# Re-timing the per-step schedule of layer norms and transposes across the four engines' loop bodies

A Trainium2 kernel in raw Bass, reviewed for correctness before it was run.

## The reference

~~~python
import numpy as np
import jax
import jax.numpy as jnp
def _softmax(x, axis=-1):
    return jax.nn.softmax(x, axis=axis)
def _gelu(x):
    return jax.nn.gelu(x, approximate=True)
def _silu(x):
    return jax.nn.silu(x)
def _sigmoid(x):
    return jax.nn.sigmoid(x)
def _layernorm(x, axis=-1, eps=1e-05):
    m = jnp.mean(x, axis=axis, keepdims=True)
    v = jnp.var(x, axis=axis, keepdims=True)
    return (x - m) / jnp.sqrt(v + eps)
def _scatter_add(tgt, idx, src, axis=0):
    return tgt.at[idx].add(src)
def _segment_sum(src, seg, n):
    return jax.ops.segment_sum(src, seg, n)
kernel_name = 'mk_sandwich_d1_jaxref_r8_f753cc'
def setup_inputs(seed: int=0):
    np.random.seed(seed)
    _w = jnp.asarray
    def _L0_attn_setup():
        import jax, jax.numpy as jnp
        import numpy as np
        B, T, IN_DIM, EMB = (8, 256, 128, 128)
        NEG_INF = -1e+30
        key = jax.random.key(seed)
        ks = jax.random.split(key, 7)
        s = 1.0 / np.sqrt(IN_DIM)
        return {'x': jax.random.normal(ks[0], (B, T, IN_DIM), dtype=jnp.float32), 'Wq': jax.random.normal(ks[1], (IN_DIM, EMB), dtype=jnp.float32) * s, 'bq': jax.random.normal(ks[2], (EMB,), dtype=jnp.float32) * 0.01, 'Wk': jax.random.normal(ks[3], (IN_DIM, EMB), dtype=jnp.float32) * s, 'bk': jax.random.normal(ks[4], (EMB,), dtype=jnp.float32) * 0.01, 'Wv': jax.random.normal(ks[5], (IN_DIM, EMB), dtype=jnp.float32) * s, 'bv': jax.random.normal(ks[6], (EMB,), dtype=jnp.float32) * 0.01}
    _L0_attn_in = _L0_attn_setup()
    def _L0_ffn_setup():
        import jax, jax.numpy as jnp
        import numpy as np
        HIDDEN = 128
        N_EXPERTS = 8
        TOP_K = 2
        INTER = 176
        N_SHARED = 2
        SCALE = 1.0
        key = jax.random.key(seed)
        ks = jax.random.split(key, 9)
        s_h = 1.0 / np.sqrt(HIDDEN)
        s_i = 1.0 / np.sqrt(INTER)
        x = jax.random.normal(ks[0], (2, 256, HIDDEN), dtype=jnp.float32)
        gate_w = jax.random.uniform(ks[1], (N_EXPERTS, HIDDEN), jnp.float32, -s_h, s_h)
        wg = jax.random.uniform(ks[2], (N_EXPERTS, HIDDEN, INTER), jnp.float32, -s_h, s_h)
        wu = jax.random.uniform(ks[3], (N_EXPERTS, HIDDEN, INTER), jnp.float32, -s_h, s_h)
        wd = jax.random.uniform(ks[4], (N_EXPERTS, INTER, HIDDEN), jnp.float32, -s_i, s_i)
        si = INTER * N_SHARED
        s_si = 1.0 / np.sqrt(si)
        swg = jax.random.uniform(ks[5], (HIDDEN, si), jnp.float32, -s_h, s_h)
        swu = jax.random.uniform(ks[6], (HIDDEN, si), jnp.float32, -s_h, s_h)
        swd = jax.random.uniform(ks[7], (si, HIDDEN), jnp.float32, -s_si, s_si)
        return {'x': x, 'gate_w': gate_w, 'wg': wg, 'wu': wu, 'wd': wd, 'swg': swg, 'swu': swu, 'swd': swd}
    _L0_ffn_in = _L0_ffn_setup()
    _d = {'L0_attn_x': _L0_attn_in['x'], 'L0_attn_Wq': _L0_attn_in['Wq'], 'L0_attn_bq': _L0_attn_in['bq'], 'L0_attn_Wk': _L0_attn_in['Wk'], 'L0_attn_bk': _L0_attn_in['bk'], 'L0_attn_Wv': _L0_attn_in['Wv'], 'L0_attn_bv': _L0_attn_in['bv'], 'L0_ffn_gate_w': _L0_ffn_in['gate_w'], 'L0_ffn_wg': _L0_ffn_in['wg'], 'L0_ffn_wu': _L0_ffn_in['wu'], 'L0_ffn_wd': _L0_ffn_in['wd'], 'L0_ffn_swg': _L0_ffn_in['swg'], 'L0_ffn_swu': _L0_ffn_in['swu'], 'L0_ffn_swd': _L0_ffn_in['swd']}
    _x0 = _d['L0_attn_x']
    _d['L0_attn_x'] = jax.random.normal(jax.random.fold_in(jax.random.key(seed), 1), (4, 1024, 128), dtype=_x0.dtype)
    del _x0
    return _d
def reference(L0_attn_x, L0_attn_Wq, L0_attn_bq, L0_attn_Wk, L0_attn_bk, L0_attn_Wv, L0_attn_bv, L0_ffn_gate_w, L0_ffn_wg, L0_ffn_wu, L0_ffn_wd, L0_ffn_swg, L0_ffn_swu, L0_ffn_swd):
    def _L0_attn_ref(x, Wq, bq, Wk, bk, Wv, bv):
        import jax, jax.numpy as jnp
        import numpy as np
        B, T, IN_DIM, EMB = (8, 256, 128, 128)
        NEG_INF = -1e+30
        q = x @ Wq + bq
        k = x @ Wk + bk
        v = x @ Wv + bv
        scale = jnp.asarray(EMB, x.dtype) ** 0.5
        scores = jnp.einsum('btd,bsd->bts', q, k) / scale
        Tq = scores.shape[-2]
        causal = jnp.tril(jnp.ones((Tq, Tq), dtype=bool))
        scores = jnp.where(causal, scores, jnp.asarray(NEG_INF, scores.dtype))
        m = jnp.max(scores, axis=(-2, -1), keepdims=True)
        e = jnp.exp(scores - m)
        w = e / jnp.sum(e, axis=(-2, -1), keepdims=True)
        return jnp.einsum('bts,bsd->btd', w, v)
    def _L0_ffn_ref(x, gate_w, wg, wu, wd, swg, swu, swd):
        import jax, jax.numpy as jnp
        import numpy as np
        HIDDEN = 128
        N_EXPERTS = 8
        TOP_K = 2
        INTER = 176
        N_SHARED = 2
        SCALE = 1.0
        B, S, H = x.shape
        xf = x.reshape(-1, H)
        T = xf.shape[0]
        logits = xf.astype(jnp.float32) @ gate_w.astype(jnp.float32).T
        scores = jax.nn.softmax(logits, axis=-1)
        topw, topi = jax.lax.top_k(scores, TOP_K)
        denom = topw.sum(axis=-1, keepdims=True) + 1e-20
        topw = topw / denom * SCALE
        wdense = jnp.zeros((T, N_EXPERTS), jnp.float32).at[jnp.arange(T)[:, None], topi].set(topw)
        hg = jnp.einsum('th,ehi->eti', xf, wg)
        hu = jnp.einsum('th,ehi->eti', xf, wu)
        eo = jnp.einsum('eti,eih->eth', jax.nn.silu(hg) * hu, wd)
        y = jnp.einsum('te,eth->th', wdense, eo)
        shared = jax.nn.silu(xf @ swg) * (xf @ swu) @ swd
        return (y + shared).reshape(B, S, H)
    x = L0_attn_x
    x = x + _layernorm(_L0_attn_ref(_layernorm(x, axis=-1), L0_attn_Wq, L0_attn_bq, L0_attn_Wk, L0_attn_bk, L0_attn_Wv, L0_attn_bv), axis=-1)
    x = x + _layernorm(_L0_ffn_ref(_layernorm(x, axis=-1), L0_ffn_gate_w, L0_ffn_wg, L0_ffn_wu, L0_ffn_wd, L0_ffn_swg, L0_ffn_swu, L0_ffn_swd), axis=-1)
    return x
_drawn_inputs = setup_inputs
def setup_inputs(seed=0):
    import zlib
    import numpy as np
    out = dict(_drawn_inputs(seed))
    spreads = {}
    factors = {'L0_attn_bq': 23.945, 'L0_attn_bk': 32.13, 'L0_attn_bv': 2.696}
    for name, (base, spread) in spreads.items():
        noise = np.random.default_rng([zlib.crc32(name.encode()), seed]).standard_normal(out[name].shape)
        drawn = base * np.exp(spread * noise) if base else spread * noise
        out[name] = jnp.asarray(drawn.astype(out[name].dtype))
    for name, factor in factors.items():
        out[name] = (out[name] * factor).astype(out[name].dtype)
    return out
~~~

## The kernel before

This version passed the check below.

Parts that the change does not touch are left out, as marked.

~~~python
from contextlib import ExitStack
import numpy as np
import concourse.bass as bass
from concourse import mybir
P = 128
NB, T, D = 4, 1024, 128
NT = T // P
HALF = 512
NH = T // HALF
TPH = HALF // P
NE, I, NS = 8, 176, 2
ROUTED, SHARED = NE * I, NS * I
FF = ROUTED + SHARED
NR = ROUTED // P
NC = -(-FF // P)
LASTC = FF - (NC - 1) * P
STEPS = NH * NC
ROUTED_STEPS = NH * NR
LAG_W, LAG_H, LAG_D = 1, 2, 4
SCORES_AT = 6
RING = 4
EPS = 1e-5
SCALE = float(D) ** -0.5
NEG = -1e30
UNITS = [(h, j) for h in range(NH) for j in range(TPH * (h + 1))]
NU = len(UNITS)
UNIT_COL = [max(0, P * j - HALF * h) for h, j in UNITS]
UNIT_AT = [sum(HALF - c for c in UNIT_COL[:u]) for u in range(NU)]
E_COLS = sum(HALF - c for c in UNIT_COL)
# ... lines 30 to 32 left out
ALU = mybir.AluOpType
ACT = mybir.ActivationFunctionType
AX = mybir.AxisListType
# ... lines 36 to 41 left out
def sandwich(nc, x, Wq, bq, Wk, bk, Wv, bv, gate_w, wg, wu, wd, swg, swu, swd, out):
    ctx = ExitStack()
    with ctx:
        def sb(name, shape, dt=F32):
            return ctx.enter_context(nc.sbuf_tensor(name, shape, dt))
        def sem(name):
            return ctx.enter_context(nc.semaphore(name))
# ... lines 49 to 72 left out
        X = sb("X", [P, NB, NT, P])
        Y = sb("Y", [P, NT, P])
        YT_h, YT_l = sb("YT_h", [P, T], F32R), sb("YT_l", [P, T], F32R)
        KK_h, KK_l = sb("KK_h", [P, T], F32R), sb("KK_l", [P, T], F32R)
        V = sb("V", [P, NT, P])
        VP = sb("VP", [P, NU, P])
        E = sb("E", [P, E_COLS])
        OT = sb("OT", [P, T])
# ... lines 81 to 96 left out
        ez = sb("ez", [P, 1])
        scratch = sb("scratch", [P, 1])
        gmax = sb("gmax", [P, NT])
        lg = sb("lg", [P, NT, NE])
# ... lines 101 to 113 left out
        S = ring[:, 0:2, :]
        TU = ring[:, 2:4, :]
        H = ring[:, 4:4 + RING, :]
        WS = sb("WS", [P, 2, HALF])
        Wg_s, Wu_s = work[:, 0:FF], work[:, FF:2 * FF]
        H_h, H_l = sb("H_h", [P, RING, HALF], F32R), sb("H_l", [P, RING, HALF], F32R)
        OF = sb("OF", [P, HALF])
# ... lines 121 to 124 left out
        FX = sb("FX", [P, TPH, P])
        def bank(name):
            return ctx.enter_context(nc.psum_tensor(name, [P, HALF], F32))
        SC = [bank("SC0"), bank("SC1")]
        GB, UB = [bank("GB0"), bank("GB1")], [bank("UB0"), bank("UB1")]
        WB, DB = bank("WB"), bank("DB")
        def score_banks(b):
            return 6 if isinstance(b, int) and b == 0 else 2
        def score_bank(b, u):
            return (SC + GB + UB)[u % score_banks(b)]
        x_loaded = sem("x_loaded")
        small_loaded = sem("small_loaded")
        wg_loaded = sem("wg_loaded")
# ... lines 138 to 146 left out
        wd_split = sem("wd_split")
        var1 = sem("var1")
        pow1 = sem("pow1")
        y_ready = sem("y_ready")
# ... lines 151 to 179 left out
        pow3 = sem("pow3")
        y2_ready = sem("y2_ready")
        y2T_ps = sem("y2T_ps")
        y2hi = sem("y2hi")
# ... lines 184 to 223 left out
        def _(sp):
            xt = x.rearrange("b (t p) d -> b p t d", p=P)
            ot = out.rearrange("b (g t p) d -> b g p t d", g=NH, p=P)
            sp.dma_start(X[:, 0, :, :], xt[0]).then_inc(x_loaded, 16)
            sp.dma_start(Wqk_s[:, 0, :], Wq).then_inc(small_loaded, 16)
            sp.dma_start(Wqk_s[:, 1, :], Wk).then_inc(small_loaded, 16)
# ... lines 230 to 248 left out
            sp.dma_start(Wd_s[0:LASTC, NC - 1, :], swd[full * P:SHARED, :]).then_inc(wd_loaded, 16)
            for b in range(1, NB):
                sp.wait_ge(x_loaded, 16 * b)
                sp.dma_start(X[:, b, :, :], xt[b]).then_inc(x_loaded, 16)
            for b in range(NB):
                for g in range(NH):
                    sp.wait_ge(out_ready, NH * b + g + 1)
                    sp.dma_start(ot[b, g], X[:, b, g * TPH:(g + 1) * TPH, :]).then_inc(out_stored, 16)
            sp.wait_ge(out_stored, 16 * NB * NH)
        @block.gpsimd
        def _(pool):
# ... lines 260 to 275 left out
            def pow_ln1(b, h):
                half = slice(h * TPH, (h + 1) * TPH)
                pool.wait_ge(var1, NH * b + h + 1)
                power(rs[:, half], ve[:, half], TPH).then_inc(pow1, 1)
            def pow_attention(b, h):
# ... lines 281 to 308 left out
            def split(hi, lo, src):
                step(nc.gpsimd.tensor_copy(hi, src))
                return nc.gpsimd.tensor_tensor(lo, src, hi.bitcast(F32), ALU.subtract)
            pool.wait_ge(wg_loaded, 32)
            split(Wg_h[:, :], Wg_l[:, :], Wg_s[:, :]).then_inc(wgu_split, 1)
            pool.wait_ge(wu_loaded, 32)
            split(Wu_h[:, :], Wu_l[:, :], Wu_s[:, :]).then_inc(wgu_split, 1)
            pow_attention(0, 0)
            pow_ln2(0, 0)
            pow_attention(0, 1)
            pow_ln2(0, 1)
            pow_ln1(1, 0)
            pow_ln1(1, 1)
            key_products(1, 0)
            key_products(1, 1)
            pool.wait_ge(wd_loaded, 48)
            split(Wd_h[:, 0:NC - 1, :], Wd_l[:, 0:NC - 1, :], Wd_s[:, 0:NC - 1, :])
            split(Wd_h[0:LASTC, NC - 1, :], Wd_l[0:LASTC, NC - 1, :], Wd_s[0:LASTC, NC - 1, :]
                  ).then_inc(wd_split, 1)
            def lower(f, k, first):
                r = rows(k % NC)
                pool.wait_ge(h_ready, f * STEPS + k + 1)
                pool.wait_ge(hi_ready, f * STEPS + k + 1)
                if k >= RING or not first:
                    pool.wait_ge(d_ps, f * STEPS + k + 1 - RING)
                q = k % RING
                nc.gpsimd.tensor_tensor(H_l[0:r, q, :], H[0:r, q, :], H_h[0:r, q, :].bitcast(F32),
                                        ALU.subtract).then_inc(lo_ready, 1)
            def ffn_pow(f, g):
                pool.wait_ge(var4, NH * f + g + 1)
                power(frs[:, :], fve[:, :], TPH).then_inc(pow4, 1)
            def body(b, first, last=False):
                f = b - 1
                for k in range(STEPS):
                    if k >= LAG_H:
                        lower(f, k - LAG_H, first)
                    elif not first:
                        lower(f - 1, STEPS + k - LAG_H, False)
                    if k == 16 and not first:
                        ffn_pow(f - 1, 1)
                    if k == 21:
                        ffn_pow(f, 0)
                    if last:
                        continue
                    if k == 12:
                        pow_attention(b, 0)
                    if k == 13:
                        pow_ln2(b, 0)
                    if k == 14:
                        pow_attention(b, 1)
                    if k == 15:
                        pow_ln2(b, 1)
                    if k == 20:
                        pow_ln1(b + 1, 0)
                        pow_ln1(b + 1, 1)
                    if k == 24:
                        key_products(b + 1, 0)
                    if k == 25:
                        key_products(b + 1, 1)
            body(1, True)
            with pool.Fori(2, NB) as b:
                body(b, False)
            body(NB, False, last=True)
            for k in range(STEPS - LAG_H, STEPS):
                lower(NB - 1, k, False)
            ffn_pow(NB - 1, 1)
        @block.tensor
        def _(pe):
            pe.wait_ge(consts, 1)
            pe.wait_ge(small_loaded, 16 * 7)
            nc.tensor.transpose(SC[0][:, 0:P], Wqk_s[:, 0, :], ident[:, :])
            nc.tensor.transpose(SC[0][:, P:2 * P], Wqk_s[:, 1, :], ident[:, :])
            nc.tensor.transpose(SC[0][:, 2 * P:2 * P + NE], gw_s[:, :], ident[0:NE, 0:NE]
                                ).then_inc(prep_ps, 1)
            pe.wait_ge(prep_act, 1)
            nc.tensor.matmul(SC[1][:, 0:P], WqkT[:, 1, :], WqkT[:, 0, :], start=True, stop=True)
            nc.tensor.matmul(SC[1][:, P:P + 1], WqkT[:, 0, :], bqk[:, 1:2], start=True, stop=True)
            nc.tensor.matmul(SC[1][:, P + 1:P + 2], bq_rep[:, :], bqk[:, 1:2], start=True, stop=True)
            nc.tensor.matmul(SC[1][:, 2 * P:3 * P], bq_rep[:, :], WqkT[:, 1, :], start=True, stop=True
                             ).then_inc(prep_ps, 1)
            def transposes(dst, src):
                for t in range(TPH):
                    last = nc.tensor.transpose(dst[:, t * P:(t + 1) * P], src(t), ident[:, :])
                return last
            def yT(b, h, alone=False):
                if h == 0 and not alone:
                    pe.wait_ge(lg_ready, b)
                if h == 1 and not alone:
                    pe.wait_ge(wT_ready, NH * (b - 1) + 1)
                pe.wait_ge(y_ready, NH * b + h + 1)
                transposes(SC[h], lambda t: Y[:, h * TPH + t, :]).then_inc(yT_ps, 1)
            def keys(b, h):
                c = slice(h * HALF, (h + 1) * HALF)
                pe.wait_ge(ylo, NH * b + h + 1)
# ... lines 403 to 409 left out
            def scores(b, u, alone=False):
                h, j = UNITS[u]
                c0 = UNIT_COL[u]
                if u == 0 and alone:
                    pe.wait_ge(v_ev, 1)
                elif u == 0:
# ... lines 416 to 459 left out
            def y2T(b, h, alone=False):
                if h == 1 and not alone:
                    pe.wait_ge(f_centred, NH * (b - 1))
                pe.wait_ge(y2_ready, NH * b + h + 1)
                transposes(SC[h], lambda t: Y[:, h * TPH + t, :]).then_inc(y2T_ps, 1)
            def gate(b):
# ... lines 466 to 471 left out
            def weightsT(b, h, alone=False, last=False):
                if h == 0 and not alone:
                    pe.wait_ge(f_centred, NH * (b - 1) + 1)
                if h == 1 and not last:
                    pe.wait_ge(v_ev, NH * (b + 1) + 1)
                if h == 1 and last:
                    pe.wait_ge(klo, NH * (b + 1) + 1)
                pe.wait_ge(whl_ready, NH * b + h + 1)
# ... lines 480 to 484 left out
            def projections(f, k, first):
# ... lines 486 to 495 left out
                split3(pe, GB[k % 2][0:r, :], Wg_h[:, ic], Wg_l[:, ic], Y2_h[:, tok], Y2_l[:, tok]).then_inc(g_ps, 1)
                if k >= 2 and (k - 2) % NC < NR:
                    pe.wait_ge(u_used, f * ROUTED_STEPS + wb_count(k - 2))
                elif k >= 2 or not first:
# ... lines 500 to 504 left out
                    return
                if c == 0:
                    pe.wait_ge(wT_ready, NH * f + g + 1)
                if k > 0 or not first:
                    pe.wait_ge(ws_ready, f * ROUTED_STEPS + wb_count(k) - 1)
                nc.tensor.matmul(WB[:, :], sel[:, c * P:(c + 1) * P], wT[:, g * HALF:(g + 1) * HALF],
                                 start=True, stop=True).then_inc(wb_ps, 1)
            def down(f, k, first):
                c, r = k % NC, rows(k % NC)
                if c == 0 and (k > 0 or not first):
                    pe.wait_ge(fo_ev, NH * f + k // NC)
                pe.wait_ge(lo_ready, f * STEPS + k + 1)
                for i, (w, hh) in enumerate([(Wd_h, H_h), (Wd_h, H_l), (Wd_l, H_h)]):
                    last = nc.tensor.matmul(DB[:, :], w[0:r, c, :], hh[0:r, k % RING, :],
                                            start=c == 0 and i == 0, stop=c == NC - 1 and i == 2)
                last.then_inc(d_ps, 1)
            def fT(f, g, b=None):
                if b is not None and g == 1:
                    pe.wait_ge(o_centred, NH * b + 1)
                if b is not None and g == 0:
                    pe.wait_ge(y2lo, NH * (b + 1))
                if b is None and g == 1:
                    pe.wait_ge(wT_ready, NH * (f + 1) + 1 if f < NB - 1 else NH * NB)
                if b is None and g == 0:
                    pe.wait_ge(f_centred, NH * f)
                pe.wait_ge(fo_ev, NH * f + g + 1)
                transposes(SC[1], lambda t: OF[:, t * P:(t + 1) * P]).then_inc(fT_ps, 1)
            def body(b, first, last=False):
                f = b - 1
                for k in range(STEPS):
                    if last or k not in (SCORES_AT + 1, SCORES_AT + 2):
                        projections(f, k, first)
                        if k >= LAG_W:
                            weights(f, k - LAG_W, first)
                        if k >= LAG_D and (last or k != SCORES_AT + 3):
                            down(f, k - LAG_D, first)
                        elif k < LAG_D and not first:
                            down(f - 1, STEPS + k - LAG_D, False)
                    if k == 13 and not first:
                        fT(f - 1, 1, None if last else b)
                    if k == 20:
                        fT(f, 0, None if last else b)
                    if k == 3:
                        weightsT(f, 1, last=last)
                    if last:
                        continue
                    if k == 0:
                        yT(b, 1)
                    if k == 1:
                        values(b, 0)
                    if k == 3:
                        keys(b, 1)
                    if k == 5:
                        values(b, 1)
                    if k == SCORES_AT:
                        scores(b, 0)
                        scores(b, 1)
                        projections(f, k + 1, first)
                        scores(b, 2)
                        weights(f, k, first)
                        scores(b, 3)
                        down(f, k + 1 - LAG_D, first)
                        scores(b, 4)
                        scores(b, 5)
                        projections(f, k + 2, first)
                        scores(b, 6)
                        weights(f, k + 1, first)
                        scores(b, 7)
                        down(f, k + 2 - LAG_D, first)
                        scores(b, 8)
                        scores(b, 9)
                        scores(b, 10)
                        scores(b, 11)
                        max_row(b)
                        down(f, k + 3 - LAG_D, first)
                        max_all(b)
                    if k == SCORES_AT + 1:
                        sum_all(b)
                        attend(b, 0, 0, TPH)
                    if k == SCORES_AT + 2:
                        attend(b, 1, 0, 2)
                    if k == SCORES_AT + 3:
                        attend(b, 1, 2, TPH)
                    if k == SCORES_AT + 4:
                        attend(b, 1, TPH, NT)
                    if k == 11:
                        oT(b, 0)
                    if k == 12:
                        oT(b, 1)
                    if k == 16:
                        y2T(b, 0)
                    if k == 18:
                        y2T(b, 1, alone=first)
                    if k == 20:
                        gate(b)
                    if k == 24:
                        yT(b + 1, 0)
                    if k == 25:
                        weightsT(b, 0)
                    if k == 26:
                        keys(b + 1, 0)
            pe.wait_ge(prep_dve, 1)
            yT(0, 0, alone=True)
            yT(0, 1, alone=True)
            keys(0, 0)
            keys(0, 1)
            values(0, 0)
            values(0, 1)
            for u in range(NU):
                scores(0, u, alone=True)
            max_row(0)
            max_all(0)
            sum_all(0)
            attend(0, 0, 0, TPH)
            attend(0, 1, 0, NT)
            oT(0, 0)
            oT(0, 1)
            y2T(0, 0)
            y2T(0, 1, alone=True)
            gate(0)
            yT(1, 0)
            keys(1, 0)
            weightsT(0, 0, alone=True)
            pe.wait_ge(wgu_split, 2)
            pe.wait_ge(consts, 2)
            pe.wait_ge(wd_split, 1)
            body(1, True)
            with pe.Fori(2, NB) as b:
                body(b, False)
            body(NB, False, last=True)
            for k in range(STEPS - LAG_D, STEPS):
                down(NB - 1, k, False)
            fT(NB - 1, 1)
        @block.scalar
        def _(act):
            act.wait_ge(small_loaded, 16 * 7)
            act.wait_ge(consts, 1)
            act.wait_ge(prep_ps, 1)
            nc.scalar.activation(bq_rep[:, :], ones[:, :], ACT.Copy, scale=bqk[:, 0:1])
            nc.scalar.activation(gwT_s[:, :], SC[0][:, 2 * P:2 * P + NE], ACT.Copy)
            nc.scalar.activation(WqkT[:, :, :], SC[0][:, 0:2 * P].rearrange("p (a n) -> p a n", a=2), ACT.Copy
                                 ).then_inc(prep_act, 1)
            def yT(b, h, alone=False):
                if h == 1 and not alone:
                    act.wait_ge(y2_moved, b)
                act.wait_ge(yT_ps, NH * b + h + 1)
# ... lines 651 to 674 left out
            def y2T(b, h, alone=False):
                if h == 0 and not alone:
                    act.wait_ge(u_ps, (b - 1) * STEPS + NC)
                act.wait_ge(y2T_ps, NH * b + h + 1)
# ... lines 679 to 695 left out
            def silu(f, k, first):
                r = rows(k % NC)
                act.wait_ge(g_ps, f * STEPS + k + 1)
                if k >= 2 and (k - 2) % NC < NR:
                    act.wait_ge(u_used, f * ROUTED_STEPS + wb_count(k - 2))
                elif k >= 2 or not first:
# ... lines 702 to 706 left out
            def body(b, first, last=False):
                f = b - 1
                for k in range(STEPS):
                    if k == 4 and not first:
                        ffn_evacuate(f - 1, 1)
                    if k == 18:
                        ffn_evacuate(f, 0)
                    silu(f, k, first)
                    if 0 < k % NC <= NR and (last or k not in (SCORES_AT + 1, SCORES_AT + 2)):
                        weights(f, k - LAG_W, first)
                    if k >= LAG_H:
                        if last or k not in (SCORES_AT + 1, SCORES_AT + 2):
                            upper(f, k - LAG_H, first)
                    elif not first:
                        upper(f - 1, STEPS + k - LAG_H, False)
                    if k == 0:
                        move_second_half(f, first)
                    if last:
                        continue
                    if k == 1:
                        yT(b, 1)
                    if k == 3:
                        keys(b, 1)
                    if k == SCORES_AT:
                        for u in range(NU):
                            exps(b, u)
                            if u == 1:
                                upper(f, k + 1 - LAG_H, first)
                            if u == 2:
                                weights(f, k, first)
                            if u == 5:
                                upper(f, k + 2 - LAG_H, first)
                            if u == 6:
                                weights(f, k + 1, first)
                        factor(b)
                    if k == 9:
                        evacuate(b, 0)
                    if k == 11:
                        evacuate(b, 1)
                    if k == 16:
                        y2T(b, 0)
                    if k == 18:
                        y2T(b, 1)
                    if k == 21:
                        gate(b)
                    if k == 24:
                        yT(b + 1, 0)
                    if k == 26:
                        keys(b + 1, 0)
            act.wait_ge(prep_dve, 1)
            yT(0, 0)
            yT(0, 1, alone=True)
            keys(0, 0)
            keys(0, 1)
            for u in range(NU):
                exps(0, u)
            factor(0)
            evacuate(0, 0)
            evacuate(0, 1)
            y2T(0, 0, alone=True)
            y2T(0, 1)
            gate(0)
            yT(1, 0)
            keys(1, 0)
            body(1, True)
            with act.Fori(2, NB) as b:
                body(b, False)
            body(NB, False, last=True)
            for k in range(STEPS - LAG_H, STEPS):
                upper(NB - 1, k, False)
            ffn_evacuate(NB - 1, 1)
        @block.vector
        def _(dve):
            v = nc.vector
            LN_STEPS = 4
            DVE_STEPS = 3 * NH * LN_STEPS + 5
            n = [0, 0]
            def step(ins):
                n[1] += 1
                ins.then_inc(dve_step, 1)
                dve.wait_ge(dve_step, n[0] * DVE_STEPS + NH * LN_STEPS + n[1])
            def begin(b):
                n[0], n[1] = b, -NH * LN_STEPS if isinstance(b, int) and b == 0 else 0
            m = [0]
            def prep(ins):
                m[0] += 1
                ins.then_inc(prep_step, 1)
                dve.wait_ge(prep_step, m[0])
            def merge(st, mu, dif, vs, ve, step):
                v.tensor_tensor(mu, st[:, :, 1], st[:, :, 4], ALU.add)
                v.tensor_tensor(dif, st[:, :, 1], st[:, :, 4], ALU.subtract)
                step(v.tensor_tensor(vs, st[:, :, 2], st[:, :, 5], ALU.add))
                v.tensor_scalar(mu, mu, 0.5, None, ALU.mult)
                step(v.scalar_tensor_tensor(dif, dif, 0.25, dif, ALU.mult, ALU.mult))
                step(v.scalar_tensor_tensor(ve, vs, 1.0 / D, dif, ALU.mult, ALU.add))
            def tiles(h):
                return slice(h * TPH, (h + 1) * TPH)
            def x_variance(slot, h, done):
                hs = tiles(h)
                for t in range(h * TPH, (h + 1) * TPH):
                    last = v.bn_stats(st[:, t, :], X[:, slot, t, :])
                step(last)
                merge(st[:, hs, :], mu[:, hs], dif[:, hs], vs[:, hs], ve[:, hs], step)
                v.tensor_scalar(ve[:, hs], ve[:, hs], EPS, None, ALU.add).then_inc(done, 1)
            def normalise(slot, h):
                for i in range(h * TPH, (h + 1) * TPH):
                    last = v.tensor_scalar(Y[:, i, :], X[:, slot, i, :], mu[:, i:i + 1], rs[:, i:i + 1],
                                           ALU.subtract, ALU.mult)
                return last
            def ln1_variance(b, slot, loaded=16 * NB, alone=False):
                if not alone:
                    dve.wait_ge(y2_ready, NH * b)
                dve.wait_ge(x_loaded, loaded)
                v.memset(scratch[:, :], 0.0)
                x_variance(slot, 0, var1)
                x_variance(slot, 1, var1)
            def ln1(b, slot, h, alone=False):
                if not alone:
                    dve.wait_ge(y2T_ps, NH * b)
                dve.wait_ge(pow1, NH * b + h + 1)
                normalise(slot, h).then_inc(y_ready, 1)
            def yT(b, h):
                c = slice(h * HALF, (h + 1) * HALF)
                dve.wait_ge(yhi, NH * b + h + 1)
                v.tensor_tensor(YT_l[:, c], SC[h][:, :], YT_h[:, c].bitcast(F32), ALU.subtract).then_inc(ylo, 1)
            def keys(b, h):
                c = slice(h * HALF, (h + 1) * HALF)
                dve.wait_ge(khi, NH * b + h + 1)
                v.scalar_tensor_tensor(KK_l[:, c], SC[h][:, :], wqbk[:, :], KK_h[:, c].bitcast(F32),
                                       ALU.add, ALU.subtract).then_inc(klo, 1)
            def values(b, h):
                dve.wait_ge(v_ps, NH * b + h + 1)
                v.tensor_tensor(V[:, h * TPH:(h + 1) * TPH, :], SC[h][:, :].rearrange("p (t d) -> p t d", d=P),
                                bv_b[:, None, :].to_broadcast([P, TPH, P]), ALU.add).then_inc(v_ev, 1)
            def key_terms(b):
                dve.wait_ge(c_products, NH * (b + 1))
                step(v.tensor_reduce(cs[:, :], OT[:, :].rearrange("p (t d) -> p t d", d=P), AX.X, ALU.add))
                v.tensor_scalar(cs[:, :], cs[:, :], bqbk[:, :], SCALE, ALU.add, ALU.mult).then_inc(c_ev, 1)
            def shift(b, u):
                dve.wait_ge(sc_ps, NU * b + u + 1)
                v.tensor_reduce(nbias[:, u:u + 1], score_bank(b, u)[:, UNIT_COL[u]:HALF], AX.X, ALU.max, negate=True
                                ).then_inc(nb, 1)
            def maximum(b):
                dve.wait_ge(nb, NU * (b + 1))
                dve.wait_ge(c_ev, b + 1)
                v.tensor_tensor(val[:, 0:TPH], cs[:, 0:TPH], nbias[:, 0:TPH], ALU.subtract)
                step(v.tensor_tensor(val[:, TPH:NU], cs[:, :], nbias[:, TPH:NU], ALU.subtract))
                v.tensor_reduce(mx[:, :], val[:, :], AX.X, ALU.max).then_inc(mx_ready, 1)
                dve.wait_ge(maxT_ps, b + 1)
                v.tensor_reduce(m1[:, :], SC[0][0:1, 0:P], AX.X, ALU.max).then_inc(m1_ready, 1)
                dve.wait_ge(maxB_ps, b + 1)
                v.tensor_scalar(nmg[:, :], SC[0][:, P:P + 1], -1.0, None, ALU.mult).then_inc(nmg_ready, 1)
            def sums(b):
                dve.wait_ge(fexp, b + 1)
# ... lines 861 to 882 left out
            def x1(b, h):
# ... lines 884 to 889 left out
                dve.wait_ge(x1_ready, NH * b + h + 1)
                v.memset(scratch[:, :], 0.0)
                x_variance(b, h, var3)
            def ln2(b, h):
                dve.wait_ge(pow3, NH * b + h + 1)
                normalise(b, h).then_inc(y2_ready, 1)
            def y2T(b, h):
                c = slice(h * HALF, (h + 1) * HALF)
# ... lines 898 to 908 left out
            GATE_STEPS = 12
# ... lines 910 to 947 left out
            def weightsT(b, h, alone=False):
                if h == 0 and not alone:
                    dve.wait_ge(wb_ps, (b - 1) * ROUTED_STEPS + NR)
                if h == 1 and not alone:
                    dve.wait_ge(wb_ps, b * ROUTED_STEPS)
                dve.wait_ge(wT_ps, NH * b + h + 1)
# ... lines 954 to 975 left out
            F_STEPS = 4 * NH
            def ffn_ln(f, g):
                count = [0]
                def fstep(ins):
                    count[0] += 1
                    ins.then_inc(f_step, 1)
                    dve.wait_ge(f_step, f * F_STEPS + g * 4 + count[0])
                dve.wait_ge(fT_ps, NH * f + g + 1)
                for t in range(TPH):
                    last = v.bn_stats(fst[:, t, :], SC[1][:, t * P:(t + 1) * P])
                fstep(last)
                merge(fst, fmu[:, :], fdif[:, :], fvs[:, :], fve[:, :], fstep)
                v.tensor_scalar(fve[:, :], fve[:, :], EPS, None, ALU.add).then_inc(var4, 1)
                v.tensor_tensor(FX[:, :, :], SC[1][:, :].rearrange("p (t d) -> p t d", d=P),
                                fmu[:, :, None].to_broadcast([P, TPH, P]), ALU.subtract).then_inc(f_centred, 1)
            def ffn_out(f, g):
                dve.wait_ge(pow4, NH * f + g + 1)
                dve.wait_ge(f_centred, NH * f + g + 1)
                for t in range(TPH):
                    xo = X[:, f, g * TPH + t, :]
                    last = v.scalar_tensor_tensor(xo, FX[:, t, :], frs[:, t:t + 1], xo, ALU.mult, ALU.add)
                last.then_inc(out_ready, 1)
            def body(b, first, last=False):
                slot = (b + 1) % NB
                f = b - 1
                for k in range(STEPS):
                    if k % NC < NR:
                        product(f, k, first)
                    if 0 < k % NC <= NR and (last or k != SCORES_AT + 1):
                        weigh(f, k - LAG_W, first)
                    if k % NC >= NR:
                        product(f, k, first)
                    if k == 0:
                        rank_experts(f, 1)
                    if k == 1:
                        choose_experts(f, 1)
                    if k == 4:
                        weightsT(f, 1, first)
                    if k == 15 and not first:
                        ffn_ln(f - 1, 1)
                    if k == 17 and not first:
                        ffn_out(f - 1, 1)
                    if k == 21:
                        ffn_ln(f, 0)
                    if k == 22:
                        ffn_out(f, 0)
                    if last:
                        continue
                    if k == 0:
                        begin(b)
                    if k == 2:
                        yT(b, 1)
                        values(b, 0)
                    if k == 3:
                        key_terms(b)
                    if k == 4:
                        keys(b, 1)
                    if k == SCORES_AT:
                        values(b, 1)
                        for u in range(NU):
                            shift(b, u)
                            if u == 3:
                                weigh(f, k, first)
                        maximum(b)
                        sums(b)
                        scale_values(b, 0)
                    if k == SCORES_AT + 1:
                        epsilon(b)
                        scale_values(b, 1)
                    if k == 12:
                        o_variance(b, 0)
                    if k == 13:
                        x1(b, 0)
                    if k == 14:
                        o_variance(b, 1)
                        ln2(b, 0)
                    if k == 15:
                        x1(b, 1)
                    if k == 16:
                        ln2(b, 1)
                    if k == 17:
                        y2T(b, 0)
                    if k == 19:
                        y2T(b, 1)
                        ln1_variance(b + 1, slot)
                    if k == 21:
                        logits(b)
                    if k == 22:
                        rank_experts(b, 0)
                    if k == 23:
                        choose_experts(b, 0)
                        ln1(b + 1, slot, 0)
                    if k == 24:
                        ln1(b + 1, slot, 1)
                    if k == 25:
                        yT(b + 1, 0)
                    if k == 26:
                        weightsT(b, 0)
                    if k == 27:
                        keys(b + 1, 0)
                        assert n[1] == DVE_STEPS, n[1]
            begin(0)
            ln1_variance(0, 0, loaded=16, alone=True)
            ln1(0, 0, 0, alone=True)
            ln1(0, 0, 1, alone=True)
            dve.wait_ge(prep_ps, 2)
            prep(v.tensor_scalar(A_h[:, :], SC[1][:, 0:P], SCALE, None, ALU.mult))
            v.scalar_tensor_tensor(A_l[:, :], SC[1][:, 0:P], SCALE, A_h[:, :].bitcast(F32), ALU.mult, ALU.subtract)
            v.tensor_scalar(wqbk[:, :], SC[1][:, P:P + 1], SCALE, None, ALU.mult)
            v.tensor_copy(bqbk[:, :], SC[1][:, P + 1:P + 2])
            v.tensor_copy(wkbq_rep[:, :], SC[1][:, 2 * P:3 * P]).then_inc(prep_dve, 1)
            yT(0, 0)
            yT(0, 1)
            keys(0, 0)
            keys(0, 1)
            values(0, 0)
            values(0, 1)
            key_terms(0)
            for u in range(NU):
                shift(0, u)
            maximum(0)
            sums(0)
            scale_values(0, 0)
            scale_values(0, 1)
            epsilon(0)
            o_variance(0, 0)
            x1(0, 0)
            o_variance(0, 1)
            ln2(0, 0)
            x1(0, 1)
            ln2(0, 1)
            y2T(0, 0)
            y2T(0, 1)
            ln1_variance(1, 1)
            ln1(1, 1, 0)
            ln1(1, 1, 1)
            logits(0)
            rank_experts(0, 0)
            choose_experts(0, 0)
            yT(1, 0)
            keys(1, 0)
            weightsT(0, 0, alone=True)
            body(1, True)
            with dve.Fori(2, NB) as b:
                body(b, False)
            body(NB, False, last=True)
            ffn_ln(NB - 1, 1)
            ffn_out(NB - 1, 1)
_INS = ["L0_attn_x", "L0_attn_Wq", "L0_attn_bq", "L0_attn_Wk", "L0_attn_bk", "L0_attn_Wv", "L0_attn_bv",
        "L0_ffn_gate_w", "L0_ffn_wg", "L0_ffn_wu", "L0_ffn_wd", "L0_ffn_swg", "L0_ffn_swu", "L0_ffn_swd"]
def kernel(**inputs):
    import concourse.bacc as _bacc
    from concourse.bass_utils import run_bass_kernel_spmd as _run
    nc = _bacc.Bacc("TRN2", target_bir_lowering=False, num_devices=1)
    arrays, args = {}, []
    for name in _INS:
        a = np.ascontiguousarray(inputs[name])
        arrays[f"in_{name}"] = a
        args.append(nc.dram_tensor(f"in_{name}", a.shape, mybir.dt.from_np(a.dtype), kind="ExternalInput").ap())
    args.append(nc.dram_tensor("out_0", (NB, T, D), F32, kind="ExternalOutput").ap())
    sandwich(nc, *args)
    r = _run(nc, [arrays], core_ids=[0])
    return r.results[0]["out_0"]
~~~

## The change

The change spreads side work more evenly over the 28 FFN steps, so that no engine waits on a chain whose links sit in the same step. The transposes and layer norm of the FFN output move later, the second layer norm gets one step per link, and `ln1_variance` is split by half. On the tensor engine, `values(b, 0)` now precedes `yT(b, 1)`, and `weightsT(b, 0)` is issued with the next batch's keys. The arithmetic and all semaphore targets stay as they were.

~~~diff
--- before.py
+++ after.py
@@ -343,11 +343,11 @@
                     if k >= LAG_H:
                         lower(f, k - LAG_H, first)
                     elif not first:
                         lower(f - 1, STEPS + k - LAG_H, False)
-                    if k == 16 and not first:
+                    if k == 18 and not first:
                         ffn_pow(f - 1, 1)
-                    if k == 21:
+                    if k == 25:
                         ffn_pow(f, 0)
                     if last:
                         continue
                     if k == 12:
@@ -355,14 +355,15 @@
                     if k == 13:
                         pow_ln2(b, 0)
                     if k == 14:
                         pow_attention(b, 1)
-                    if k == 15:
+                    if k == 16:
                         pow_ln2(b, 1)
                     if k == 20:
                         pow_ln1(b + 1, 0)
+                    if k == 21:
                         pow_ln1(b + 1, 1)
-                    if k == 24:
+                    if k == 23:
                         key_products(b + 1, 0)
                     if k == 25:
                         key_products(b + 1, 1)
             body(1, True)
@@ -539,20 +540,19 @@
                         if k >= LAG_D and (last or k != SCORES_AT + 3):
                             down(f, k - LAG_D, first)
                         elif k < LAG_D and not first:
                             down(f - 1, STEPS + k - LAG_D, False)
-                    if k == 13 and not first:
+                    if k == 17 and not first:
                         fT(f - 1, 1, None if last else b)
-                    if k == 20:
+                    if k == 23:
                         fT(f, 0, None if last else b)
                     if k == 3:
                         weightsT(f, 1, last=last)
                     if last:
                         continue
-                    if k == 0:
-                        yT(b, 1)
                     if k == 1:
                         values(b, 0)
+                        yT(b, 1)
                     if k == 3:
                         keys(b, 1)
                     if k == 5:
                         values(b, 1)
@@ -592,17 +592,16 @@
                     if k == 12:
                         oT(b, 1)
                     if k == 16:
                         y2T(b, 0)
-                    if k == 18:
+                    if k == 20:
                         y2T(b, 1, alone=first)
-                    if k == 20:
+                    if k == 21:
                         gate(b)
                     if k == 24:
                         yT(b + 1, 0)
-                    if k == 25:
+                    if k == 26:
                         weightsT(b, 0)
-                    if k == 26:
                         keys(b + 1, 0)
             pe.wait_ge(prep_dve, 1)
             yT(0, 0, alone=True)
             yT(0, 1, alone=True)
@@ -744,11 +743,11 @@
                     if k == 11:
                         evacuate(b, 1)
                     if k == 16:
                         y2T(b, 0)
-                    if k == 18:
+                    if k == 20:
                         y2T(b, 1)
-                    if k == 21:
+                    if k == 22:
                         gate(b)
                     if k == 24:
                         yT(b + 1, 0)
                     if k == 26:
@@ -812,15 +811,15 @@
                 for i in range(h * TPH, (h + 1) * TPH):
                     last = v.tensor_scalar(Y[:, i, :], X[:, slot, i, :], mu[:, i:i + 1], rs[:, i:i + 1],
                                            ALU.subtract, ALU.mult)
                 return last
-            def ln1_variance(b, slot, loaded=16 * NB, alone=False):
-                if not alone:
-                    dve.wait_ge(y2_ready, NH * b)
-                dve.wait_ge(x_loaded, loaded)
-                v.memset(scratch[:, :], 0.0)
-                x_variance(slot, 0, var1)
-                x_variance(slot, 1, var1)
+            def ln1_variance(b, slot, h, loaded=16 * NB, alone=False):
+                if h == 0:
+                    if not alone:
+                        dve.wait_ge(y2_ready, NH * b)
+                    dve.wait_ge(x_loaded, loaded)
+                    v.memset(scratch[:, :], 0.0)
+                x_variance(slot, h, var1)
             def ln1(b, slot, h, alone=False):
                 if not alone:
                     dve.wait_ge(y2T_ps, NH * b)
                 dve.wait_ge(pow1, NH * b + h + 1)
@@ -1010,15 +1009,15 @@
                     if k == 1:
                         choose_experts(f, 1)
                     if k == 4:
                         weightsT(f, 1, first)
-                    if k == 15 and not first:
+                    if k == 18 and not first:
                         ffn_ln(f - 1, 1)
-                    if k == 17 and not first:
+                    if k == 19 and not first:
                         ffn_out(f - 1, 1)
-                    if k == 21:
+                    if k == 25:
                         ffn_ln(f, 0)
-                    if k == 22:
+                    if k == 26:
                         ffn_out(f, 0)
                     if last:
                         continue
                     if k == 0:
@@ -1047,36 +1046,37 @@
                     if k == 13:
                         x1(b, 0)
                     if k == 14:
                         o_variance(b, 1)
+                    if k == 15:
                         ln2(b, 0)
-                    if k == 15:
+                    if k == 16:
                         x1(b, 1)
-                    if k == 16:
+                    if k == 17:
                         ln2(b, 1)
-                    if k == 17:
                         y2T(b, 0)
-                    if k == 19:
+                    if k == 20:
+                        ln1_variance(b + 1, slot, 0)
+                    if k == 21:
                         y2T(b, 1)
-                        ln1_variance(b + 1, slot)
-                    if k == 21:
+                        ln1_variance(b + 1, slot, 1)
+                    if k == 22:
                         logits(b)
-                    if k == 22:
+                        ln1(b + 1, slot, 0)
+                    if k == 23:
                         rank_experts(b, 0)
-                    if k == 23:
+                    if k == 24:
                         choose_experts(b, 0)
-                        ln1(b + 1, slot, 0)
-                    if k == 24:
                         ln1(b + 1, slot, 1)
                     if k == 25:
                         yT(b + 1, 0)
-                    if k == 26:
+                    if k == 27:
                         weightsT(b, 0)
-                    if k == 27:
                         keys(b + 1, 0)
                         assert n[1] == DVE_STEPS, n[1]
             begin(0)
-            ln1_variance(0, 0, loaded=16, alone=True)
+            ln1_variance(0, 0, 0, loaded=16, alone=True)
+            ln1_variance(0, 0, 1)
             ln1(0, 0, 0, alone=True)
             ln1(0, 0, 1, alone=True)
             dve.wait_ge(prep_ps, 2)
             prep(v.tensor_scalar(A_h[:, :], SC[1][:, 0:P], SCALE, None, ALU.mult))
@@ -1105,9 +1105,10 @@
             x1(0, 1)
             ln2(0, 1)
             y2T(0, 0)
             y2T(0, 1)
-            ln1_variance(1, 1)
+            ln1_variance(1, 1, 0)
+            ln1_variance(1, 1, 1)
             ln1(1, 1, 0)
             ln1(1, 1, 1)
             logits(0)
             rank_experts(0, 0)
~~~

## The check

The check is the build for the chip, then a run in the instruction-level simulator with its race detector on. The run must end, and the outputs must be finite and agree with the reference within bounds. The ways it can end:

A. it passes
B. a data race: two accesses to the same memory (SBUF, PSUM or DRAM) that nothing orders, a PSUM bank conflict among them
C. a semaphore race: a wait that different increments can meet, or an increment or clear that is not ordered with a wait and can change what the wait sees
D. deadlock or hang: instructions wait on each other for ever, whether the build finds the cycle, the simulator stops, or the run times out
E. NaN or inf turns up in an output or on the way
F. wrong values: finite, but they differ from the reference by more than the check allows
G. a read of memory that was never written or still holds another tile's data, or an access out of bounds
H. the build refuses the kernel: no space, an operand or instruction that the hardware rules do not allow, or a check of the builder such as low-precision accumulation
I. the chip stops the program with an error

## The review, before the run

**`OF`: least trusted.** `OF = sb("OF", [P, HALF])` is a single buffer. ACT `ffn_evacuate` fills it from `DB`, and PE `fT` reads it through `OF[:, t * P:(t + 1) * P]`. The read-after-write order is explicit: `pe.wait_ge(fo_ev, NH * f + g + 1)`. The opposite order is the concern: `ffn_evacuate(f, 0)`, at ACT step 18, must not start before `fT(f - 1, 1)` has finished reading.

- Before: `fT(f - 1, 1)` ran at PE step 13. `ffn_evacuate(f, 0)` needs `down(f, 13)`, issued at PE step 17 (13 + `LAG_D`). Waiting on `d_ps` for that down therefore also proved the transposes done.
- After: `if k == 17 and not first: fT(f - 1, 1, ...)` stands below `down(f, k - LAG_D, first)` in the same step. PE order is now `down(f, 13)`, then `fT(f - 1, 1)`. The `d_ps` increment reaching `f * 28 + 14` no longer says anything about the four transposes.
- Other paths to ACT 18: ACT 17 needs `g_ps` and `wb_ps` of PE 17, both issued before `fT`, and `upper(f, 15)`, which needs DVE 16. None follows `fT`. DVE's wait on `fT_ps` is in `ffn_ln` at step 18, and nothing ACT waits for before its evacuation comes after that.

Only an explicit `fT_ps` wait in `ffn_evacuate` would close this. Its body is not shown. Five lines are hidden between the `elif` in `silu` and `def body`. Two must finish `silu` (a wait and an activation). Three remain, enough for a `def`, one wait and one activation. That fits a lone `d_ps` wait, and the kernel often omits implied waits: `y2T(b, 0)` relies on `y2_ready` alone to know `SC[0]` is free. Without that wait, ACT writes `OF` while PE reads it, from trip b = 2 on and again in the last body.

The other direction still holds. `ffn_evacuate(f - 1, 1)` at ACT 4 needs `down(f - 1, 27)` at PE 3, after `fT(f - 1, 0)` at PE 23 of the previous body.

**Bank `SC[1]`: safe.** The order is `fT(f-1,1)` at 17, `y2T(b,1)` at 20, `fT(f,0)` at 23, `weightsT(b,0)` at 26, `yT(b+1,1)` at step 1. Each link has its wait: `f_centred >= NH*(b-1)`, `y2lo >= NH*(b+1)`, `f_centred >= NH*(b-1)+1`, `wT_ready >= NH*b+1`. The closing `fT(NB-1,1)` follows DVE 25 through `h_ready` of step 27, `lo_ready`, `d_ps` and `fo_ev`.

**Bank `SC[0]`: safe.** `y2T(b,0)` still follows `o_variance(b,1)`, because `ln2(b,0)` stays behind it on DVE. `gate` at 21 and `yT(b+1,0)` at 24 are ordered by `lg_ready`.

**`Y`, `mu`, `rs`, `ve`: safe.** The half-0 call waits for `y2_ready >= NH*b`, which covers both halves, and half 1 follows in program order. `ln1` still waits on `y2T_ps` and `pow1`. Pool works on one half's columns while DVE writes the other's.

**`FX`, `frs`, `fve`: safe.** `ffn_out(f-1,1)` at DVE 19 precedes `ffn_ln(f,0)` at 25, whose `f_step` waits cover it before `FX` is written, and it waited on `pow4`.

**`OT`: safe.** `key_products(b+1,0)` waits for `y_ready` (its body is hidden, the order unchanged), which follows `y2T_ps`, which follows both `oT`.

**Counts.** `x_variance` makes four steps per half, so two calls still make eight. The total stays at `DVE_STEPS` = 29 and the assert holds. `var1`, `pow1`, `y_ready` and `f_centred` keep their order.

**Deadlock.** Links run forward:
- DVE 16 → Pool 16 → DVE 17.
- PE 17 → DVE 18 → Pool 18 → DVE 19.
- PE 20 → ACT 20 → DVE 21 → PE 21 → DVE 22.
- PE 23 → DVE 25 → Pool 25 → DVE 26, and DVE 25 → PE 26 → DVE 27.

PE `down` at step k needs only Pool extras up to k - 3, so there is no cycle. `values(b,0)` ahead of `yT(b,1)` needs only the earlier `keys(b,0)`.

**Numerics, shapes, space.** No operand, shape or allocation changes.

Chances: A 21%, B 68%, C 2%, D 4%, E 1%, F 3%, G 0.5%, H 0.5%, I 0%.
Forecast: B

## The result

The version failed with a data race.

~~~text
RaceCondition: Single-core race (core 0)
WRITE(OF) without proper synchronization with prior op READ(OF) which is PE instruction #809, but this WRITE is only synchronized with PE instructions through #808.
Prior Instruction I-1863 :  PE Matmult wait:S[fo_ev]>=R[PE_tmp_1860] out=[dt.float32@SC1_set:[[512, 128], [1, 128]]] in=[dt.float32@ident_set:[[128, 128], [1, 128]], dt.float32@OF_set:[[512, 128], [1, 128]]] start_tensor_calc=True stop_tensor_calc=True is_transpose=True tile_size=(128, 128) tile_position=(0, 0) 
Current Instruction I-3169 : ACT Activation wait:S[d_ps]>=R[Activation_tmp_3110] out=[dt.float32@OF_set:[[512, 128], [1, 512]]] in=[dt.float32@DB_set:[[512, 128], [1, 512]], 0, 1, 0] func=ActivationFunctionType.Copy  update:S[fo_ev]++1
~~~

## The repair

A later version passed the same check. Against the failing version:

~~~diff
--- before.py
+++ after.py
@@ -535,19 +535,19 @@
                 for k in range(STEPS):
                     if last or k not in (SCORES_AT + 1, SCORES_AT + 2):
                         projections(f, k, first)
                         if k >= LAG_W:
                             weights(f, k - LAG_W, first)
                         if k >= LAG_D and (last or k != SCORES_AT + 3):
                             down(f, k - LAG_D, first)
                         elif k < LAG_D and not first:
                             down(f - 1, STEPS + k - LAG_D, False)
-                    if k == 17 and not first:
+                    if k == 16 and not first:
                         fT(f - 1, 1, None if last else b)
                     if k == 23:
                         fT(f, 0, None if last else b)
                     if k == 3:
                         weightsT(f, 1, last=last)
                     if last:
                         continue
                     if k == 1:
                         values(b, 0)
~~~

## Why

**The fault.** `OF` is a single SBUF buffer, `OF = sb("OF", [P, HALF])`. ACT `ffn_evacuate` writes it from `DB`, and the tensor engine's `fT` reads it through `OF[:, t * P:(t + 1) * P]`. The read waits for the write through `fo_ev`. For the next write to wait for the read, the latest tensor-engine increment that ACT waits on, as far as the printed code shows, is the one behind its `d_ps` wait, the one wait the tool prints on the failing activation.

That wait covers the read only if the transposes stand before the matching `down` in the tensor engine's program. The sizes give NC = 14 and STEPS = 28. Half 0 of iteration f is complete after `down(f, 13)`, which raises `d_ps` to f * 28 + 14. With LAG_D = 4 it is issued at tensor-engine step 17.

- In the version before, `fT(f - 1, 1)` stood at step 13. When `d_ps` reached f * 28 + 14, the four transposes had already completed.
- The change made it `if k == 17 and not first:`. In step 17 the code first calls `down(f, k - LAG_D, first)`, which is `down(f, 13)`, and calls `fT` below it. The increment now comes before the transposes, so ACT may write `OF` while they still read it.

The message has this shape. The reader is a transpose of `OF` into `SC1` that carries the `fo_ev` wait. The writer is an activation from `DB` to `OF` with `wait:S[d_ps]`. The write is ordered "through #808" and the read is #809, the very next number. Nothing but `fT`'s own waits lies between the last matmul of `down(f, 13)` and the first transpose, so #808 is most likely that matmul.

**The repair.** Its only changed line is `if k == 16 and not first:`. Step 16 issues `down(f, 12)` and then `fT(f - 1, 1)`; step 17 issues `down(f, 13)`. The awaited increment again follows the transposes in one in-order engine, so the write is truly ordered after the read. This is a cure, by the same implied order the version before had, and not a silencing of the check. No wait was added, so the order still depends on `fT(f - 1, 1)` standing ahead of `down(f, 13)`. Step 16 is the last step for which that holds with `fT` placed below `down`.

All other edits stayed in place in the version that passed: `fT(f, 0)` at 23, the split `ln1_variance`, and the moves of `y2T`, `gate`, `weightsT` and the Pool powers. They have nothing to do with the fault.

An explicit wait on `fT_ps` in `ffn_evacuate` would order the pair wherever `fT` stands, if placed so as not to close a cycle (not run).

**Not settled.** Both printed waits compare against registers, which points to the `Fori` body rather than the unrolled last one. Which trip it was is not shown. The last body has the same order, but the run stopped at its first report. What the tool's # numbers count is not stated, and whether the simulated output would have been wrong is not shown.

## On a chip

Yes, it could do harm: the engines run their own instruction streams and are ordered only by semaphores (the Trainium skill, "Trainium Architecture — The Big Picture"), so ACT could overwrite columns of `OF` before the transposes read them and mix the next batch's FFN output into the layer norm, with no error. Whether it would strike depends on timing, since the transposes stand straight after the matmul that raises `d_ps`; no run on a chip is shown, and this rests on the code and that page.

## The review in hindsight

The review named the buffer, both instructions and the mechanism, and chose the right letter. The deciding step was to ask what the `d_ps` increment still proves: it computed that `down(f, 13)` is issued at step 17, saw that the new line "stands below `down(f, k - LAG_D, first)` in the same step", and compared that with step 13 before. It then looked for other routes by which ACT could learn of the transposes and found none. With the body of `ffn_evacuate` not printed, it counted the omitted lines to argue that a lone `d_ps` wait fits, and the tool's print of that wait agrees.

One sentence is too narrow: "Only an explicit `fT_ps` wait in `ffn_evacuate` would close this." That leaves out a wait on another tensor-engine increment issued after the transposes, such as the `g_ps` of step 18 that `silu` waits for (not run), and the repair closed it by moving the transposes one step earlier. The claim that it happens "again in the last body" follows from the code and is shown by no run.

## What to carry to other kernels

When a schedule is re-timed, list for each single buffer the wait that protects its next write, and check what that wait still proves at the new positions. An increment attached to an instruction of an in-order compute engine covers at most that instruction and those issued before it, so moving a read past it drops that order though no wait was edited. Work out the issue step with its lag, and inside one step read the order of the calls: here step 16 passed and step 17 raced.
